# A change to a kernel

A Trainium2 kernel in Tile for eight cores. Each change is traced through the code before it is run; then its result is given, and at the end why.

## The inputs

From the reference program:

~~~python
kernel_name = 'mk_audio_tower_d1_tok_audfeat512_r4_164f15'
~~~

The reference program's inputs, by name, type and shape, before any split over the cores:

~~~text
x: bfloat16 [64, 512, 128]
L0_tok_W0: bfloat16 [128, 1024]
L0_tok_b0: bfloat16 [128]
L0_tok_pos0: bfloat16 [1, 127, 128]
L0_tok_W1: bfloat16 [128, 2048]
L0_tok_b1: bfloat16 [128]
L0_tok_pos1: bfloat16 [1, 63, 128]
L0_tok_W2: bfloat16 [128, 4096]
L0_tok_b2: bfloat16 [128]
L0_tok_pos2: bfloat16 [1, 31, 128]
L0_tok_scale_emb: bfloat16 [3, 128]
L0_attn_W_qkv: bfloat16 [128, 1536]
L0_attn_W_out: bfloat16 [512, 128]
L0_attn_b_out: bfloat16 [128]
L0_ffn_gate_w: bfloat16 [8, 128]
L0_ffn_gate_b: bfloat16 [8]
L0_ffn_sw1: bfloat16 [2, 512, 128]
L0_ffn_sb1: bfloat16 [2, 512]
L0_ffn_sw2: bfloat16 [2, 128, 512]
L0_ffn_sb2: bfloat16 [2, 128]
L0_ffn_rw1: bfloat16 [8, 512, 128]
L0_ffn_rb1: bfloat16 [8, 512]
L0_ffn_rw2: bfloat16 [8, 128, 512]
L0_ffn_rb2: bfloat16 [8, 128]
~~~

## The kernel

This version passes the check below.

~~~python
import numpy as np
import concourse.tile as tile
from concourse import mybir, bass
AX = ("core_a", "core_b", "hbm")
BF = mybir.dt.bfloat16
F32 = mybir.dt.float32
H16 = mybir.dt.float16
ALU = mybir.AluOpType
ACT = mybir.ActivationFunctionType
X = mybir.AxisListType.X
NT = 221
G = 4
GC = 2 * NT
SEG = [(0, 127, 4, 8), (127, 63, 8, 16), (190, 31, 16, 32)]
def input_shard_spec():
    return {"x": (AX, None, None)}
def kernel(tc, ins, outs):
    nc = tc.nc
    out = outs[0]
    PS = bass.MemoryType.PSUM
    from contextlib import ExitStack
    es = ExitStack()
    with es:
        cp = es.enter_context(tc.tile_pool(name="const", bufs=1))
        wk = es.enter_context(tc.tile_pool(name="work", bufs=2))
        zp = es.enter_context(tc.tile_pool(name="zp", bufs=4, space=PS))
        mp = es.enter_context(tc.tile_pool(name="mp", bufs=3, space=PS))
        rp = es.enter_context(tc.tile_pool(name="rp", bufs=1, space=PS))
        ident = nc.inline_tensor(np.eye(128, dtype=np.float32), name="ident_np")
        idb = cp.tile([128, 128], BF, name="idb")
        nc.gpsimd.dma_start(idb[:], ident[:])
        idh = cp.tile([128, 128], H16, name="idh")
        nc.vector.tensor_copy(idh[:], idb[:])
        mhalf = cp.tile([128, 4], F32, name="mhalf")
        nc.vector.memset(mhalf[:], -0.5)
        ones1 = cp.tile([1, 128], BF, name="ones1")
        nc.vector.memset(ones1[:], 1.0)
        xT = cp.tile([128, 1, 4096], BF, name="xT")
        WT = [cp.tile([128, 8 * 2 ** i, 128], BF, name=f"WT{i}") for i in range(3)]
        xf = ins["x"].rearrange("b t f -> (b t) f")
        nc.sync.dma_start_transpose(xT[:, :, 0:2048], xf[0:2048, :])
        for i in range(3):
            nc.sync.dma_start_transpose(WT[i][:], ins[f"L0_tok_W{i}"][:, :])
        xv = xT[:].rearrange("p o (b t) -> p (o b) t", t=512)
        posT = cp.tile([128, NT], F32, name="posT")
        for i, (o, n, s, T) in enumerate(SEG):
            pt = cp.tile([128, 128], BF, name=f"pt{i}")
            nc.gpsimd.dma_start(pt[:n, :], ins[f"L0_tok_pos{i}"][0, :, :])
            bs = cp.tile([128, 2], BF, name=f"bs{i}")
            nc.gpsimd.dma_start(bs[:, 0:1], ins[f"L0_tok_b{i}"][:].rearrange("(d o) -> d o", o=1))
            nc.gpsimd.dma_start(bs[:, 1:2], ins["L0_tok_scale_emb"][i, :].rearrange("(d o) -> d o", o=1))
            ps = mp.tile([128, 512], BF, name="mm")
            nc.tensor.transpose(ps[:, :n], pt[:n, :], idb[:n, :n])
            bsum = wk.tile([128, 1], F32, name="bsum")
            nc.vector.tensor_tensor(bsum[:], bs[:, 0:1], bs[:, 1:2], op=ALU.add)
            nc.vector.tensor_scalar(posT[:, o:o + n], ps[:, :n], bsum[:], None, op0=ALU.add)
        wqkv = cp.tile([128, 1536], BF, name="wqkv")
        nc.gpsimd.dma_start(wqkv[:], ins["L0_attn_W_qkv"][:, :])
        hT = cp.tile([128, 8, 256], H16, name="hT")
        nc.vector.memset(hT[:, :, NT:], 0.0)
        hTok = cp.tile([128, 8, 2, 128], H16, name="hTok")
        h2 = cp.tile([128, 8, 2, 128], F32, name="h2")
        fin = cp.tile([128, 8, 256], BF, name="fin")
        W1T = cp.tile([128, 10, 512], BF, name="W1T")
        W2T = cp.tile([128, 4, 10, 128], BF, name="W2T")
        b1T = cp.tile([128, 40], F32, name="b1T")
        gwT = cp.tile([128, 8], BF, name="gwT")
        gb = cp.tile([128, 8], BF, name="gb")
        sb2 = cp.tile([2, 128], BF, name="sb2")
        ones2 = cp.tile([2, 128], BF, name="ones2")
        rb2 = cp.tile([8, 128], BF, name="rb2")
        def load_ffn():
            nc.sync.dma_start_transpose(W1T[:, 0:2, :].rearrange("p e f -> p (e f)").unsqueeze(1), ins["L0_ffn_sw1"].rearrange("e f d -> (e f) d"))
            nc.sync.dma_start_transpose(W1T[:, 2:10, :].rearrange("p e f -> p (e f)").unsqueeze(1), ins["L0_ffn_rw1"].rearrange("e f d -> (e f) d"))
            nc.sync.dma_start_transpose(W2T[:, :, 0:2, :].rearrange("p c e d -> p c (e d)"), ins["L0_ffn_sw2"].rearrange("e d f -> (e d) f"))
            nc.sync.dma_start_transpose(W2T[:, :, 2:10, :].rearrange("p c e d -> p c (e d)"), ins["L0_ffn_rw2"].rearrange("e d f -> (e d) f"))
            b1n = cp.tile([40, 128], BF, name="b1n")
            nc.scalar.dma_start(b1n[0:8, :], ins["L0_ffn_sb1"].rearrange("e (c p) -> (e c) p", p=128))
            nc.scalar.dma_start(b1n[8:40, :], ins["L0_ffn_rb1"].rearrange("e (c p) -> (e c) p", p=128))
            ps = mp.tile([128, 512], BF, name="mm")
            nc.tensor.transpose(ps[:, :40], b1n[:], idb[:40, :40])
            nc.vector.tensor_copy(b1T[:], ps[:, :40])
            gwn = cp.tile([8, 128], BF, name="gwn")
            nc.scalar.dma_start(gwn[:], ins["L0_ffn_gate_w"][:, :])
            ps = mp.tile([128, 512], BF, name="mm")
            nc.tensor.transpose(ps[:, :8], gwn[:], idb[:8, :8])
            nc.vector.tensor_copy(gwT[:], ps[:, :8])
            nc.scalar.dma_start(gb[:], ins["L0_ffn_gate_b"].rearrange("(o d) -> o d", o=1).to_broadcast([128, 8]))
            nc.scalar.dma_start(sb2[:], ins["L0_ffn_sb2"][:, :])
            nc.vector.memset(ones2[:], 1.0)
            nc.scalar.dma_start(rb2[:], ins["L0_ffn_rb2"][:, :])
        def embed(H, step=4):
            for i, (o, n, s, T) in enumerate(SEG):
                ps = mp.tile([128, 512], F32, name="mm")
                for t in range(T):
                    nc.tensor.matmul(ps[:, :4 * n].rearrange("p (b n) -> p b n", b=4), WT[i][:, t, :],
                                     xv[:, 4 * H:4 * H + 4, t:t + s * (n - 1) + 1:s], start=t == 0, stop=t == T - 1)
                    if t % step == step - 1 and t < T - 1:
                        yield
                for g in range(2):
                    ov = hT[:, 4 * H + 2 * g:4 * H + 2 * g + 2, o:o + n]
                    iv = ps[:, 2 * g * n:2 * (g + 1) * n].rearrange("p (b n) -> p b n", b=2)
                    pv = posT[:, o:o + n].unsqueeze(1).to_broadcast([128, 2, n])
                    nc.vector.tensor_tensor(ov, iv, pv, op=ALU.add)
                yield
        def layernorm(src, dst, tag, n=4):
            st = wk.tile([128, 4, 6], F32, name="st" + tag)
            mv = wk.tile([128, 4, 2], F32, name="mv" + tag)
            for c in range(n):
                nc.vector.bn_stats(st[:, c, :], src[:, c, :])
            for c in range(n):
                nc.vector.bn_aggr(mv[:, c, :], st[:, c, :])
            rs = wk.tile([128, 4], F32, name="rs" + tag)
            nc.gpsimd.tensor_scalar(rs[:, :n], mv[:, :n, 1], 1e-5, None, op0=ALU.add)
            nc.gpsimd.tensor_tensor(rs[:, :n], rs[:, :n], mhalf[:, :n], op=ALU.pow)
            yield
            for c in range(n):
                nc.vector.tensor_scalar(dst[:, c, :], src[:, c, :], mv[:, c, 0:1], rs[:, c:c + 1], op0=ALU.subtract, op1=ALU.mult)
        def run(*gens):
            gens = [list_steps(x) for x in gens]
            pos = [0.0] * len(gens)
            live = [True] * len(gens)
            while any(live):
                k = min((i for i in range(len(gens)) if live[i]), key=lambda i: pos[i])
                try:
                    if len(gens[k]) > 2:
                        with tc.high_priority(offset=gens[k][2]):
                            next(gens[k][0])
                    else:
                        next(gens[k][0])
                    pos[k] += 1.0 / gens[k][1]
                except StopIteration:
                    live[k] = False
        def list_steps(x):
            return x
        def take(it, n):
            for _ in range(n):
                try:
                    yield next(it)
                except StopIteration:
                    return
        run((embed(0, 99), 3))
        wout = cp.tile([128, 4, 128], BF, name="wout")
        nc.gpsimd.dma_start(wout[:], ins["L0_attn_W_out"].rearrange("(c p) d -> p c d", p=128))
        bout = cp.tile([128, 128], BF, name="bout")
        nc.gpsimd.dma_start(bout[:], ins["L0_attn_b_out"].rearrange("(o d) -> o d", o=1).to_broadcast([128, 128]))
        NA = 4
        Abuf = [cp.tile([128, 8, 256], H16, name=f"A{i}") for i in range(NA)]
        for a in Abuf:
            nc.vector.memset(a[:], 0.0)
        k8 = np.arange(1, 9, dtype=np.float32)
        invk_np = nc.inline_tensor(np.tile(1.0 / k8, (128, 4)).astype(np.float32), name="invk_np")
        invk = cp.tile([128, 32], F32, name="invk")
        nc.gpsimd.dma_start(invk[:], invk_np[:])
        rst_np = nc.inline_tensor(np.tile((np.arange(8) != 0).astype(np.float32), (128, 4)), name="rst_np")
        rst = cp.tile([128, 32], F32, name="rst")
        nc.gpsimd.dma_start(rst[:], rst_np[:])
        def const(name, arr, dt):
            t = cp.tile(list(arr.shape), dt, name=name)
            src = nc.inline_tensor(np.ascontiguousarray(arr.astype(np.float32)), name=name + "_np")
            nc.gpsimd.dma_start(t[:], src[:])
            return t
        r128 = np.arange(128)
        tri = const("tri", r128[:, None] < r128[None, :], H16)
        iota16 = const("iota16", np.tile(np.arange(1, 17), (128, 1)), F32)
        hmask = const("hmask", -1.0 * ((r128[:, None] // 16) == (np.arange(512)[None, :] // 64)).reshape(128, 4, 128), F32)
        k16 = np.arange(16)
        invk16 = const("invk16", np.tile(1.0 / (k16 + 1), (128, 1)), F32)
        rst16 = const("rst16", np.tile(k16 != 0, (128, 1)), F32)
        ones128 = cp.tile([128, 128], H16, name="ones128")
        nc.vector.memset(ones128[:], 1.0)
        errA = cp.tile([128, 8, 16], F32, name="errA")
        errS = cp.tile([128, 8], F32, name="errS")
        c8b = [cp.tile([128, 2, 8, 8], F32, name=f"c8_{i}") for i in range(2)]
        ntb = [cp.tile([128, 2, 8], F32, name=f"nt_{i}") for i in range(2)]
        smb = [cp.tile([128, 2, 8], F32, name=f"sm8_{i}") for i in range(2)]
        Pzb = [cp.tile([128, 2, 4, 64], H16, name=f"Pz_{i}") for i in range(2)]
        for i in range(2):
            nc.gpsimd.memset(c8b[i][:], 0.0)
            nc.gpsimd.memset(ntb[i][:], -1.0)
            nc.gpsimd.memset(smb[i][:], 0.0)
            nc.gpsimd.memset(Pzb[i][:], 0.0)
        ebase = cp.tile([128, 32], F32, name="ebase")
        nc.gpsimd.memset(ebase[:], float(np.e))
        qkv = {}
        OTs = {}
        ATd = {}
        IM = (128, NT - 128)
        xnTs = {}
        lastT = [None]
        def tk(t, b0, nb):
            return t[:, b0:b0 + nb].rearrange("p b c d -> p (b c) d")
        def preA(g):
            hg = tk(hTok, 2 * g, 2)
            hTf = hT[:, 2 * g:2 * g + 2].rearrange("p b t -> p (b t)")
            if g == 0:
                pt = mp.tile([128, 512], H16, name="mm")
                for c in range(4):
                    nc.tensor.transpose(pt[:, c * 128:(c + 1) * 128], hTf[:, c * 128:(c + 1) * 128], idh[:])
                nc.scalar.copy(hg.rearrange("p c d -> p (c d)"), pt[:])
            else:
                nc.sync.dma_start_transpose(hg, hTf)
            yield
            xn = wk.tile([128, 4, 128], H16, name="xn")
            yield from layernorm(hg, xn[:], "1")
            nc.gpsimd.tensor_tensor(tk(h2, 2 * g, 2), hg, bout[:].unsqueeze(1).to_broadcast([128, 4, 128]), op=ALU.add)
            xnT = wk.tile([128, 512], H16, name="xnT")
            xnTs[g] = xnT
            if g == 0:
                pt = mp.tile([128, 512], H16, name="mm")
                for c in range(4):
                    nc.tensor.transpose(pt[:, c * 128:(c + 1) * 128], xn[:, c, :], idh[:])
                nc.scalar.copy(xnT[:], pt[:])
            else:
                for c in range(4):
                    lastT[0] = nc.sync.dma_start_transpose(xnT[:, c * 128:(c + 1) * 128].unsqueeze(1), xn[:, c, :])
            yield
        def preB(g):
            xnT = xnTs[g]
            qk = wk.tile([128, 8, GC], H16, name="qk")
            v = wk.tile([128, 2, 2, 512], H16, name="v")
            qkv[g] = (qk, v)
            work = [("q", c, 0) for c in (0, 4, 1, 5, 2, 6, 3, 7)] + [("v", b, jc) for b in range(2) for jc in range(2)]
            for i in range(0, 12, 2):
                for kind, c, jc in work[i:i + 2]:
                    ps = mp.tile([128, 512], F32, name="mm")
                    if kind == "q":
                        nc.tensor.matmul(ps[:, :GC].rearrange("p (b n) -> p b n", b=2), wqkv[:, c * 128:(c + 1) * 128], xnT[:].rearrange("p (b t) -> p b t", b=2)[:, :, :NT], start=True, stop=True)
                        nc.scalar.activation(qk[:, c, :], ps[:, :GC], ACT.Copy, scale=0.125 if c < 4 else 1.0)
                    else:
                        nc.tensor.matmul(ps[:IM[jc], :], xnT[:, c * 256 + jc * 128:c * 256 + jc * 128 + IM[jc]], wqkv[:, 1024:1536], start=True, stop=True)
                        nc.scalar.activation(v[:IM[jc], c, jc, :], ps[:IM[jc], :], ACT.Copy)
                yield
        def s1all():
            zs = {}
            def zmm(q):
                B, r = divmod(q, 4)
                it, quad = divmod(r, 2)
                g, b = divmod(B, 2)
                qk = qkv[g][0]
                im = IM[it]
                z = [zp.tile([128, 512], F32, name="z") for _ in range(2)]
                zs[q] = z
                for hp in range(2):
                    for par in range(2):
                        c = quad * 2 + hp
                        nc.tensor.matmul(z[par][:im, hp * NT:(hp + 1) * NT],
                                         qk[par * 64:par * 64 + 64, c, b * NT + it * 128:b * NT + it * 128 + im],
                                         qk[par * 64:par * 64 + 64, 4 + c, b * NT:(b + 1) * NT], start=True, stop=True)
            zmm(0)
            for q in range(32):
                B, r = divmod(q, 4)
                it, quad = divmod(r, 2)
                im = IM[it]
                A = Abuf[(2 * B + it) % NA]
                c8 = c8b[B % 2]
                nt = ntb[B % 2]
                sm8 = smb[B % 2]
                z = zs.pop(q)
                if q < 31:
                    zmm(q + 1)
                for par in range(2):
                    for hp in range(2):
                        nc.vector.max(c8[:im, it, quad * 4 + hp * 2 + par, :], z[par][:im, hp * NT:(hp + 1) * NT])
                q4 = slice(quad * 4, quad * 4 + 4)
                cs = wk.tile([128, 4, 8], F32, name="cs")
                csf = cs[:im].rearrange("p a b -> p (a b)")
                nc.vector.tensor_tensor_scan(csf, rst[:im], c8[:im, it, q4, :].rearrange("p a b -> p (a b)"), 0.0, op0=ALU.mult, op1=ALU.add)
                nc.vector.scalar_tensor_tensor(csf, csf, -1.0, invk[:im], op0=ALU.add, op1=ALU.mult)
                nc.vector.tensor_reduce(nt[:im, it, q4], cs[:im], axis=X, op=ALU.max, negate=True)
                yield
                for par in range(2):
                    for hp in range(2):
                        hh = quad * 4 + hp * 2 + par
                        nc.scalar.activation(A[:im, hh, :NT], z[par][:im, hp * NT:(hp + 1) * NT], ACT.Relu, bias=nt[:im, it, hh:hh + 1], accum_out=sm8[:im, it, hh:hh + 1])
                if quad == 1:
                    AT = wk.tile([128, 16, 128], H16, name="AT", bufs=4)
                    ir = 128 if it == 0 else 96
                    nc.sync.dma_start_transpose(AT[:, :, :ir], A[:ir].rearrange("p h j -> p (h j)"))
                    ATd.setdefault(B, []).append(AT)
                yield
        def s2(B):
            g, b = divmod(B, 2)
            qk, v = qkv[g]
            A2 = [Abuf[(2 * B + it) % NA] for it in range(2)]
            c8 = c8b[B % 2]
            nt = ntb[B % 2]
            Pz = Pzb[B % 2]
            fl = wk.tile([128, 2, 8], H16, name="fl")
            nc.vector.tensor_scalar(fl[:], smb[B % 2][:], 1.0001, None, op0=ALU.is_gt)
            pr_ = rp.tile([128, 512], F32, name="mm")
            nc.tensor.matmul(pr_[:, 0:8], tri[:], fl[:, 0, :], start=True, stop=True)
            nc.tensor.matmul(pr_[:, 8:16], tri[:], fl[:, 1, :], start=True, stop=False)
            nc.tensor.matmul(pr_[:, 8:16], ones128[:], fl[:, 0, :], start=False, stop=True)
            yield
            sid = errA[:, B]
            nc.vector.scalar_tensor_tensor(sid, pr_[:, 0:16], 1.0, fl[:].rearrange("p a b -> p (a b)"), op0=ALU.add, op1=ALU.mult)
            diag = Pz[:].rearrange("p i b x -> p (i b) x")
            dg = bass.AP(diag.tensor, diag.offset, [diag.ap[0], [64, 8], [48, 2], [1, 16]])
            Pc = wk.tile([128, 16, 16], H16, name="Pc")
            nc.vector.tensor_tensor(Pc[:], iota16[:].unsqueeze(1).to_broadcast([128, 16, 16]), sid.unsqueeze(2).to_broadcast([128, 16, 16]), op=ALU.is_equal)
            nc.gpsimd.tensor_copy(dg, Pc[:].rearrange("p (a b) x -> p a b x", b=2))
            yield
            pT = rp.tile([128, 512], H16, name="mm")
            for it in range(2):
                nc.tensor.transpose(pT[:, it * 128:(it + 1) * 128], Pc[:, it * 8:(it + 1) * 8, :].rearrange("p h x -> p (h x)"), idh[:])
            yield
            PT = wk.tile([128, 256], H16, name="PT")
            nc.scalar.copy(PT[:], pT[:, :256])
            R = rp.tile([128, 512], F32, name="mm")
            for it in range(2):
                for par in range(2):
                    for blk in range(4):
                        nc.tensor.matmul(R[blk * 32:blk * 32 + 32, :NT], Pz[:IM[it], it, blk, par * 32:par * 32 + 32], A2[it][:IM[it], blk * 2 + par, :NT],
                                         start=(it == 0 and par == 0), stop=(it == 1 and par == 1), skip_group_check=True, tile_position=(0, blk * 32))
            yield
            c16 = wk.tile([128, 16], F32, name="c16")
            z2 = wk.tile([128, NT], F32, name="z2")
            nc.vector.max(c16[:, 0:8], R[:, :NT])
            nc.vector.match_replace(z2[:], c16[:, 0:8], R[:, :NT], -1e30)
            nc.vector.max(c16[:, 8:16], z2[:])
            yield
            cs2 = wk.tile([128, 16], F32, name="cs2")
            nc.vector.tensor_tensor_scan(cs2[:], rst16[:], c16[:], 0.0, op0=ALU.mult, op1=ALU.add)
            nc.vector.scalar_tensor_tensor(cs2[:], cs2[:], -1.0, invk16[:], op0=ALU.add, op1=ALU.mult)
            delta = wk.tile([128, 1], F32, name="delta")
            nc.vector.tensor_reduce(delta[:], cs2[:], axis=X, op=ALU.max)
            nc.vector.tensor_scalar(delta[:], delta[:], 0.0, None, op0=ALU.max)
            nc.gpsimd.tensor_tensor(errS[:, B:B + 1], c16[:, 15:16], delta[:], op=ALU.subtract)
            Rm = wk.tile([128, 256], H16, name="Rm")
            nc.vector.tensor_scalar(Rm[:, :NT], R[:, :NT], delta[:], None, op0=ALU.min)
            yield
            pR = rp.tile([128, 512], H16, name="mm")
            for jc in range(2):
                nc.tensor.transpose(pR[:IM[jc], jc * 128:(jc + 1) * 128], Rm[:, jc * 128:jc * 128 + IM[jc]], idh[:])
            yield
            RT = wk.tile([128, 256], H16, name="RT")
            nc.scalar.copy(RT[:, :128], pR[:, :128])
            nc.scalar.copy(RT[:IM[1], 128:], pR[:IM[1], 128:256])
            yield
            pO = rp.tile([128, 512], F32, name="mm")
            for jc in range(2):
                for blk in range(4):
                    nc.tensor.matmul(pO[blk * 32:blk * 32 + 32, :128], RT[:IM[jc], jc * 128 + blk * 32:jc * 128 + blk * 32 + 32], v[:IM[jc], b, jc, blk * 128:(blk + 1) * 128],
                                     start=jc == 0, stop=jc == 1, skip_group_check=True, tile_position=(0, blk * 32))
            yield
            Ou = wk.tile([128, 128], F32, name="Ou")
            nc.scalar.copy(Ou[:], pO[:, :128])
            Oc = wk.tile([128, 4, 128], H16, name="Oc")
            nc.gpsimd.tensor_tensor(Oc[:], Ou[:].unsqueeze(1).to_broadcast([128, 4, 128]), hmask[:], op=ALU.mult)
            yield
            ATs = ATd[B]
            OT = wk.tile([128, 4, NT], H16, name="OT")
            for p2 in range(2):
                ps = mp.tile([128, 512], F32, name="mm")
                for pp in range(2):
                    pr = p2 * 2 + pp
                    nc.tensor.matmul(ps[:, pp * NT:(pp + 1) * NT], Oc[:, pr, :], PT[:, :NT], start=True, stop=False, skip_group_check=True)
                    for it in range(2):
                        im = IM[it]
                        for jc in range(2):
                            jn = IM[jc]
                            for par in range(2):
                                h = pr * 2 + par
                                nc.tensor.matmul(ps[par * 64:par * 64 + 64, pp * NT + it * 128:pp * NT + it * 128 + im],
                                                 v[:jn, b, jc, h * 64:(h + 1) * 64], ATs[it][:jn, h * 2 + jc, :im],
                                                 start=False, stop=jc == 1, skip_group_check=True)
                yield
                nc.vector.tensor_copy(OT[:, p2 * 2:p2 * 2 + 2, :], ps[:, :2 * NT].rearrange("p (a n) -> p a n", a=2))
            ps = mp.tile([128, 512], F32, name="mm")
            outproj(ps, OT)
            yield
            for c in range(2):
                nc.vector.tensor_tensor(h2[:IM[c], B, c], ps[:IM[c], c * 128:(c + 1) * 128], h2[:IM[c], B, c], op=ALU.add)
        def outproj(ps, OT):
            for c in range(2):
                for k in range(4):
                    nc.tensor.matmul(ps[:IM[c], c * 128:(c + 1) * 128], OT[:, k, c * 128:c * 128 + IM[c]], wout[:, k, :], start=k == 0, stop=k == 3)
        heads = {}
        def head(key, src, nb):
            nC = 2 * nb
            xn = wk.tile([128, 4, 128], H16, name="xn2")
            yield from layernorm(src, xn[:], "2", nC)
            yield
            pt = mp.tile([128, 512], H16, name="mm")
            for c in range(nC):
                nc.tensor.transpose(pt[:, c * 128:(c + 1) * 128], xn[:, c, :], idh[:])
            yield
            xT2 = wk.tile([128, 512], H16, name="xT2")
            nc.vector.tensor_copy(xT2[:, :nC * 128], pt[:, :nC * 128])
            yield
            pg = mp.tile([128, 512], F32, name="mm")
            for c in range(nC):
                nc.tensor.matmul(pg[:, c * 8:(c + 1) * 8], xT2[:, c * 128:(c + 1) * 128], gwT[:], start=True, stop=True)
            yield
            lg = wk.tile([128, nC, 8], F32, name="lg" + str(nb))
            nc.vector.tensor_tensor(lg[:], pg[:, :nC * 8].rearrange("p (c e) -> p c e", e=8), gb[:].unsqueeze(1).to_broadcast([128, nC, 8]), op=ALU.add)
            m8 = wk.tile([128, nC, 8], F32, name="m8" + str(nb))
            for c in range(nC):
                nc.vector.max(m8[:, c, :], lg[:, c, :])
            ex = wk.tile([128, nC, 8], F32, name="ex" + str(nb))
            nc.vector.tensor_tensor(ex[:], lg[:], m8[:, :, 0:1].to_broadcast([128, nC, 8]), op=ALU.subtract)
            nc.scalar.activation(ex[:], ex[:], ACT.Tanh, scale=0.5)
            yield
            den = wk.tile([128, nC, 8], F32, name="den" + str(nb))
            nc.vector.tensor_scalar(den[:], ex[:], -1.0, 1.0, op0=ALU.mult, op1=ALU.add)
            nc.vector.reciprocal(den[:], den[:])
            nc.vector.scalar_tensor_tensor(ex[:], ex[:], 1.0, den[:], op0=ALU.add, op1=ALU.mult)
            sm = wk.tile([128, nC], F32, name="sm" + str(nb))
            nc.vector.tensor_reduce(sm[:], ex[:], axis=X, op=ALU.add)
            nc.vector.reciprocal(sm[:], sm[:])
            mk = wk.tile([128, nC, 8], F32, name="mk" + str(nb))
            nc.vector.tensor_tensor(mk[:], lg[:], m8[:, :, 1:2].to_broadcast([128, nC, 8]), op=ALU.is_ge)
            nc.vector.tensor_tensor(ex[:], ex[:], mk[:], op=ALU.mult)
            cwt = wk.tile([128, nC, 8], F32, name="cwt" + str(nb))
            nc.vector.tensor_tensor(cwt[:], ex[:], sm[:].unsqueeze(2).to_broadcast([128, nC, 8]), op=ALU.mult)
            cwb = wk.tile([128, nC, 8], BF, name="cwb" + str(nb))
            nc.vector.tensor_copy(cwb[:], cwt[:])
            yield
            pcw = mp.tile([128, 512], BF, name="mm")
            for c in range(nC):
                nc.tensor.transpose(pcw[:8, c * 128:(c + 1) * 128], cwb[:, c, :], idb[:])
            yield
            cwT = wk.tile([8, 512], BF, name="cwT")
            nc.vector.tensor_copy(cwT[:, :nC * 128], pcw[:8, :nC * 128])
            heads[key] = (xT2, cwt, cwT)
            yield
        def body(key, h2g, fing, nb, wide):
            xT2, cwt, cwT = heads[key]
            nC = 2 * nb
            xv2 = xT2[:, :nb * 256].rearrange("p (b t) -> p b t", b=nb)[:, :, :NT]
            acc = wk.tile([128, 4, 128], F32, name="acc")
            hrs = {}
            pend = []
            def w1(e, half):
                if half == 0:
                    hrs[e] = wk.tile([128, 4, GC], H16, name="hr", bufs=3)
                hr = hrs[e]
                for c in (2 * half, 2 * half + 1):
                    ps = (zp if wide[0] else mp).tile([128, 512], F32, name="z" if wide[0] else "mm")
                    nc.tensor.matmul(ps[:, :nb * NT].rearrange("p (b n) -> p b n", b=nb), W1T[:, e, c * 128:(c + 1) * 128], xv2, start=True, stop=True)
                    nc.scalar.activation(hr[:, c, :nb * NT], ps[:, :nb * NT], ACT.Gelu, bias=b1T[:, e * 4 + c:e * 4 + c + 1])
            def w2(ps, es_, cs):
                for c in cs:
                    cm = IM[c % 2]
                    o = ps[:cm, c * 128:(c + 1) * 128]
                    first = True
                    if es_[0] == 0:
                        nc.tensor.matmul(o, ones2[:, :cm], sb2[:], start=True, stop=False)
                        nc.tensor.matmul(o, cwT[:, c * 128:c * 128 + cm], rb2[:], start=False, stop=False)
                        first = False
                    for ee in es_:
                        for k in range(4):
                            nc.tensor.matmul(o, hrs[ee][:, k, c // 2 * NT + c % 2 * 128:c // 2 * NT + c % 2 * 128 + cm], W2T[:, k, ee, :], start=first, stop=(ee == es_[-1] and k == 3))
                            first = False
            def comb(ps, e):
                if e == 1:
                    pv = ps[:].rearrange("p (b c d) -> p b c d", c=2, d=128)
                    av = acc[:].rearrange("p (b c) d -> p b c d", c=2)
                    hv = h2g.rearrange("p (b c) d -> p b c d", c=2)
                    for c in range(2):
                        nc.vector.tensor_tensor(av[:IM[c], :nb, c], pv[:IM[c], :nb, c], hv[:IM[c], :, c], op=ALU.add)
                else:
                    for c in range(nC):
                        cm = IM[c % 2]
                        dst = acc[:cm, c, :] if e < 9 else fing[:cm, c // 2, c % 2 * 128:c % 2 * 128 + 128]
                        nc.vector.scalar_tensor_tensor(dst, ps[:cm, c * 128:(c + 1) * 128], cwt[:cm, c, e - 2:e - 1], acc[:cm, c, :], op0=ALU.mult, op1=ALU.add)
            ps = None
            for e in range(11):
                if ps is not None:
                    comb(ps, e - 2)
                    ps = None
                if e < 10:
                    w1(e, 0)
                    yield
                    w1(e, 1)
                if e >= 2:
                    ps = mp.tile([128, 512], F32, name="mm")
                    w2(ps, [0, 1] if e == 2 else [e - 1], range(nC))
                yield
            comb(ps, 9)
        nc.gpsimd.memset(fin[:, :, 128:], 0.0)
        run((preA(0), 3))
        run((preB(0), 7))
        nc.sync.dma_start_transpose(xT[:, :, 2048:], xf[2048:, :])
        E1 = embed(1)
        def drain(gen):
            for _ in gen:
                pass
        def slow():
            invf = wk.tile([128, 224], F32, name="invf", bufs=1)
            inv_np = nc.inline_tensor(np.tile(1.0 / np.arange(1, 225), (128, 1)).astype(np.float32), name="invf_np")
            nc.sync.dma_start(invf[:], inv_np[:])
            with tc.For_i(0, G, 1) as gi:
                hg = hTok[:, bass.ds(gi * 2, 2)].rearrange("p b c d -> p (b c) d")
                h2g = h2[:, bass.ds(gi * 2, 2)].rearrange("p b c d -> p (b c) d")
                fing = fin[:, bass.ds(gi * 2, 2)]
                xn = wk.tile([128, 4, 128], H16, name="xn")
                drain(layernorm(hg, xn[:], "1"))
                nc.gpsimd.tensor_tensor(h2g, hg, bout[:].unsqueeze(1).to_broadcast([128, 4, 128]), op=ALU.add)
                xnT = wk.tile([128, 512], H16, name="xnT")
                pt = mp.tile([128, 512], H16, name="mm")
                for c in range(4):
                    nc.tensor.transpose(pt[:, c * 128:(c + 1) * 128], xn[:, c, :], idh[:])
                nc.scalar.copy(xnT[:], pt[:])
                xnTs["s"] = xnT
                drain(preB("s"))
                qk, v = qkv["s"]
                for b in range(2):
                    OT = wk.tile([128, 4, NT], H16, name="OT")
                    ATs = []
                    for it in range(2):
                        im = IM[it]
                        zc = wk.tile([128, 8, 256], F32, name="zc", tag="every")
                        cf = wk.tile([128, 8, 256], F32, name="cf", tag="every")
                        def zquad(quad):
                            z = [zp.tile([128, 512], F32, name="z") for _ in range(2)]
                            for hp in range(2):
                                for par in range(2):
                                    c = quad * 2 + hp
                                    nc.tensor.matmul(z[par][:im, hp * NT:(hp + 1) * NT],
                                                     qk[par * 64:par * 64 + 64, c, b * NT + it * 128:b * NT + it * 128 + im],
                                                     qk[par * 64:par * 64 + 64, 4 + c, b * NT:(b + 1) * NT], start=True, stop=True)
                            return z
                        for quad in range(2):
                            z = zquad(quad)
                            for hp in range(2):
                                for par in range(2):
                                    nc.scalar.copy(zc[:im, quad * 4 + hp * 2 + par, :NT], z[par][:im, hp * NT:(hp + 1) * NT])
                        with tc.For_i(0, 28, 1) as r:
                            for h in range(8):
                                m = wk.tile([128, 8], F32, name="m8s")
                                nc.vector.max(m[:im], zc[:im, h, :NT])
                                nc.vector.match_replace(zc[:im, h, :NT], m[:im], zc[:im, h, :NT], -1e30)
                                nc.vector.tensor_copy(cf[:im, h, bass.ds(r * 8, 8)], m[:im])
                        ntf = wk.tile([128, 8], F32, name="ntf")
                        for h in range(8):
                            nc.vector.tensor_tensor_scan(cf[:im, h, :224], ones128[:im, 0:1].to_broadcast([im, 224]), cf[:im, h, :224], 0.0, op0=ALU.mult, op1=ALU.add)
                            nc.vector.scalar_tensor_tensor(cf[:im, h, :224], cf[:im, h, :224], -1.0, invf[:im], op0=ALU.add, op1=ALU.mult)
                        nc.vector.tensor_reduce(ntf[:im], cf[:im, :, :224], axis=X, op=ALU.max, negate=True)
                        A = Abuf[it]
                        for quad in range(2):
                            z = zquad(quad)
                            for h in range(4):
                                hh = quad * 4 + h
                                nc.scalar.activation(A[:im, hh, :NT], z[h % 2][:im, h // 2 * NT:(h // 2 + 1) * NT], ACT.Relu, bias=ntf[:im, hh:hh + 1])
                        AT = wk.tile([128, 16, 128], H16, name="AT", bufs=4)
                        ATs.append(AT)
                        for q in range(4):
                            pt = mp.tile([128, 512], H16, name="mm")
                            for j in range(4):
                                hj = q * 4 + j
                                nc.tensor.transpose(pt[:, j * 128:j * 128 + im], A[:im, hj // 2, hj % 2 * 128:hj % 2 * 128 + 128], idh[:im, :im])
                            nc.vector.tensor_copy(AT[:, q * 4:q * 4 + 4, :im], pt[:].rearrange("p (a i) -> p a i", a=4)[:, :, :im])
                    for p2 in range(2):
                        ps = mp.tile([128, 512], F32, name="mm")
                        for pp in range(2):
                            pr = p2 * 2 + pp
                            for it in range(2):
                                im = IM[it]
                                for jc in range(2):
                                    jn = IM[jc]
                                    for par in range(2):
                                        h = pr * 2 + par
                                        nc.tensor.matmul(ps[par * 64:par * 64 + 64, pp * NT + it * 128:pp * NT + it * 128 + im],
                                                         v[:jn, b, jc, h * 64:(h + 1) * 64], ATs[it][:jn, h * 2 + jc, :im],
                                                         start=jc == 0, stop=jc == 1, skip_group_check=True)
                        nc.vector.tensor_copy(OT[:, p2 * 2:p2 * 2 + 2, :], ps[:, :2 * NT].rearrange("p (a n) -> p a n", a=2))
                    ps = mp.tile([128, 512], F32, name="mm")
                    outproj(ps, OT)
                    for c in range(2):
                        nc.vector.tensor_tensor(h2g[:IM[c], 2 * b + c], ps[:IM[c], c * 128:(c + 1) * 128], h2g[:IM[c], 2 * b + c], op=ALU.add)
                drain(head("s", h2g, 2))
                drain(body("s", h2g, fing, 2, [True]))
        if True:
            S1 = s1all()
            W = [False]
            U = [(0, 2), (2, 2), (4, 2), (6, 1), (7, 1)]
            F = {}
            def hd(u):
                b0, nb = U[u]
                yield from head(u, tk(h2, b0, nb), nb)
                F[u] = body(u, tk(h2, b0, nb), fin[:, b0:b0 + nb], nb, W)
            def chain(*gens):
                for x in gens:
                    yield from x() if callable(x) else x
            for k in range(9):
                jobs = []
                if k == 8:
                    W[0] = True
                if k < 8:
                    jobs.append((take(S1, 8), 8))
                if k >= 1:
                    jobs.append((s2(k - 1), 15))
                if k == 0:
                    def late():
                        for _ in range(4):
                            yield
                        yield from preA(1)
                    jobs.append((late(), 7))
                if k <= 1:
                    jobs.append((take(E1, 7 + 99 * k), 7))
                if k % 2 == 0 and 2 <= k <= 4:
                    jobs.append((preA((k + 2) // 2), 3))
                if k % 2 == 1 and k < 7:
                    jobs.append((preB((k + 1) // 2), 9))
                if k in (3, 5, 7):
                    f = (k - 3) // 2
                    jobs.append((chain(hd(f), lambda f=f: take(F[f], 8 if k == 7 else 5)), 17 if k == 7 else 14))
                if k in (4, 6):
                    jobs.append((take(F[(k - 4) // 2], 11), 11))
                if k in (5, 7):
                    jobs.append((F[(k - 5) // 2], 7))
                if k == 8:
                    jobs.append((F[2], 14))
                    jobs.append((chain(hd(3), lambda: take(F[3], 3)), 14))
                run(*jobs)
                if k == 0:
                    with tc.issue_after(lastT[0].ins):
                        load_ffn()
            run((hd(4), 9), (F[3], 18))
            run((F[4], 21))
        eb = wk.tile([128, 2], F32, name="eb")
        nc.vector.tensor_reduce(eb[:, 0:1], errA[:].rearrange("p a b -> p (a b)"), axis=X, op=ALU.max)
        nc.vector.tensor_scalar(eb[:, 0:1], eb[:, 0:1], 16.5, None, op0=ALU.is_gt)
        nc.vector.tensor_reduce(eb[:, 1:2], errS[:], axis=X, op=ALU.max)
        ebh = wk.tile([128, 1], H16, name="ebh")
        nc.vector.scalar_tensor_tensor(ebh[:], eb[:, 1:2], 0.0, eb[:, 0:1], op0=ALU.is_gt, op1=ALU.max)
        pe_ = mp.tile([128, 512], F32, name="mm")
        nc.tensor.matmul(pe_[:, 0:1], ones128[:], ebh[:], start=True, stop=True)
        nc.vector.tensor_copy(fin[96:128, 7, 128:129], pe_[96:128, 0:1])
        ov = out.rearrange("(r b) t d -> r (b t) d", r=8)
        def publish(u):
            b0, nb = U[u]
            every = wk.tile([128, 8, nb * 256], BF, name=f"every{nb}", tag="every")
            with tc.collective(replica_groups=[list(range(8))], shared_outs=[every[:]], sems=1) as cc:
                inc = cc.remote_dma_broadcast_einops(every[:], fin[:, b0:b0 + nb].rearrange("p b f -> p (b f)"), remote_sem=cc.sems[0], repeat="R p f -> S p R f")
                cc.wait_inc(cc.sems[0], inc, acquire=[every[:]])
            for c in range(2 * nb):
                cm = IM[c % 2]
                r0 = (b0 + c // 2) * NT + c % 2 * 128
                nc.sync.dma_start(ov[:, r0:r0 + cm, :].rearrange("r p d -> p r d"), every[:cm, :, c * 128:(c + 1) * 128])
            return every
        for u in range(len(U)):
            every = publish(u)
        fmax = wk.tile([128, 1], F32, name="fmax")
        nc.vector.tensor_reduce(fmax[96:128], every[96:128, :, 128], axis=X, op=ALU.max)
        ei = wk.tile([128, 1], mybir.dt.int32, name="ei")
        nc.vector.tensor_copy(ei[96:128], fmax[96:128])
        flag = nc.values_load(ei[96:97, 0:1], min_val=0, max_val=128)
        with tc.If(flag > 0):
            slow()
            for u in range(len(U)):
                publish(u)
~~~

## The check

Each version is built for the chip and then run in the instruction-level simulator with its race detector on. The run must end, and the outputs must be finite and agree with the reference within bounds. A version can fail by a data race, a semaphore race, a deadlock, NaN or inf, wrong values, a read of memory that it has not written, or a refusal by the build. The simulator fills memory that was never written with NaN and refuses most reads of bytes that still belong to an earlier tile. Tile gives a tile its slot at its first write; tiles of one tag take their slots in the order in which the code first writes them, while other ready work may be reordered; a deadlock over slots is found when the kernel is built.

## Change 1, to the kernel above

~~~diff
--- before.py
+++ after.py
@@ -163,7 +163,7 @@
         r128 = np.arange(128)
         tri = const("tri", r128[:, None] < r128[None, :], H16)
         iota16 = const("iota16", np.tile(np.arange(1, 17), (128, 1)), F32)
-        hmask = const("hmask", -1.0 * ((r128[:, None] // 16) == (np.arange(512)[None, :] // 64)).reshape(128, 4, 128), F32)
+        hmask = const("hmask", -1.0 * (((r128[:, None] // 16) % 2) == (r128[None, :] // 64)), F32)
         k16 = np.arange(16)
         invk16 = const("invk16", np.tile(1.0 / (k16 + 1), (128, 1)), F32)
         rst16 = const("rst16", np.tile(k16 != 0, (128, 1)), F32)
@@ -344,10 +344,8 @@
                     nc.tensor.matmul(pO[blk * 32:blk * 32 + 32, :128], RT[:IM[jc], jc * 128 + blk * 32:jc * 128 + blk * 32 + 32], v[:IM[jc], b, jc, blk * 128:(blk + 1) * 128],
                                      start=jc == 0, stop=jc == 1, skip_group_check=True, tile_position=(0, blk * 32))
             yield
-            Ou = wk.tile([128, 128], F32, name="Ou")
-            nc.scalar.copy(Ou[:], pO[:, :128])
-            Oc = wk.tile([128, 4, 128], H16, name="Oc")
-            nc.gpsimd.tensor_tensor(Oc[:], Ou[:].unsqueeze(1).to_broadcast([128, 4, 128]), hmask[:], op=ALU.mult)
+            Oc = wk.tile([128, 128], H16, name="Oc")
+            nc.vector.tensor_tensor(Oc[:], pO[:, :128], hmask[:], op=ALU.mult)
             yield
             ATs = ATd[B]
             OT = wk.tile([128, 4, NT], H16, name="OT")
@@ -355,7 +353,7 @@
                 ps = mp.tile([128, 512], F32, name="mm")
                 for pp in range(2):
                     pr = p2 * 2 + pp
-                    nc.tensor.matmul(ps[:, pp * NT:(pp + 1) * NT], Oc[:, pr, :], PT[:, :NT], start=True, stop=False, skip_group_check=True)
+                    nc.tensor.matmul(ps[:, pp * NT:(pp + 1) * NT], Oc[pr * 32:pr * 32 + 32, :], PT[pr * 32:pr * 32 + 32, :NT], start=True, stop=False, skip_group_check=True, tile_position=(pr * 32, 0))
                     for it in range(2):
                         im = IM[it]
                         for jc in range(2):
~~~

### Trace

1. The diff by hunk:
   - `hmask` shrinks from [128, 4, 128] to [128, 128] F32, with a new mask expression.
   - `Ou` (ScalarE copy) and the GpSimd multiply go. `Oc` becomes [128, 128] H16, written by one VectorE multiply that reads `pO` in PSUM (pool `rp`, tag "mm").
   - The first matmul of each pair uses 32 rows of `Oc` and `PT` with `tile_position=(pr * 32, 0)`, into the same `ps` columns.

2. Mask value. The old mask was -1 where p//16 equals (pr·128 + col)//64 = 2pr + col//64. For pr=0 that is rows 0-15 for col<64 and 16-31 for col≥64. For pr=1 it is rows 32-47 and 48-63; for pr=3 it is 96-111 and 112-127. The new mask is -1 where (p//16)%2 equals col//64. Row 40: 2%2=0, so col<64. Row 120: 7%2=1, so col≥64. Inside rows 32pr to 32pr+31 the two agree, and outside them the old stationary operand was zero. Dropping those rows removes only zero terms. The sign stays -1.

3. Does `PT` have the matching rows? `Pc[:, it*8:(it+1)*8, :]` flattened as (h x) puts h·16+x on the partition after the transpose. Heads 2pr and 2pr+1 are rows 32pr to 32pr+31. `nc.scalar.copy(PT[:], pT[:, :256])` writes all 128 rows and 256 columns before the read of 221. `pO[blk*32:...]` holds v columns `blk*128:(blk+1)*128`, so pair blk sits on rows 32·blk, as the slice wants.

4. Is every byte of the new PSUM read written? The blk loop covers quadrants 0-31, 32-63, 64-95 and 96-127, each 128 columns, with jc=0 start and jc=1 accumulate. All of `pO[:, :128]` is defined, so no NaN meets a zero in the mask.

5. VectorE operand legality. One tensor input is PSUM (`pO`) and one is SBUF (`hmask`); the output is SBUF H16. The Trainium skill's PSUM page allows at most one PSUM tensor input, which holds. There is only one SBUF tensor input, so the unequal-quadrant hang has no first party. GpSimd no longer takes part. The shapes are [128,128] on all three. The value rounded to H16 is the same fp32 product as before.

6. Ordering of the replacement. Removing `Ou` removes the ScalarE-to-GpSimd wait. The new writer of `Oc` and its PE reader are tracked through the tile. `pO` is the sole slot of `rp`; the next first write there is `pr_` of the next `s2`, which waits for the VectorE read instead of the ScalarE read. That read depends on the `pO` matmuls, which depend on `RT`, `Rm` and `v`; none depends on the next `rp` tile. No slot cycle appears.

7. New matmul geometry. Stationary is [32,128], moving is [32,221], output is [128,221], start partitions are 0, 32, 64, 96. Row positions equal the operands' start partitions and column position 0 equals the output start, as the skill's TensorE page requires at 0/32/64/96. For pr=3, `Oc[96:128]` with (96, 0) stays inside 128 rows. Both operands are H16.

8. Do different row tiles meet in one bank? The skill's PSUM page warns of a collision for two row tiles of one tiling mode. In p2=0, the row-0 tile writes columns 0-220, then eight matmuls with K=128 or 93 write the same bank, then the row-32 tile writes 221-441. The neighbours of each 32-row tile in this bank occupy all four row groups: v[:128] fully, and v[:93] reaches rows 64-92, thus groups 0-2. Hence rows 32-63 overlap either. For p2=1, row 96 comes after a K=93 matmul: do rows 96-127 escape it? A 32-row granularity would give groups 0-2, disjoint from group 3. Tile heights are 32, 64 or 128, so K=93 runs as a 128-row tile; with that the overlap holds. This is the tightest point.

9. Mixed heights in one bank also occur in `w2`: `ones2[:, :cm]` with K=2, `cwT` with K=8, then K=128, accumulating together, so a 32-row tile feeding a full-height group computes as intended.

10. Accumulation bits. The pp=0 start sets all its columns on four quadrants, and the later `start=False` matmuls add. The pp=1 start clears the bank's bits, but pp=0 has had its last add, and its data stays. Columns end at 442 of 512.

11. Space falls: `hmask` by 1536 bytes, `Oc` by 768 bytes per slot, and `Ou` vanishes. The slow path uses neither `Oc` nor `hmask`.

12. Forecast: the algebra is identical and the waits are regenerated. The riskiest access is the (96, 0) matmul into the bank just written by a K=93 matmul; the full-height tile of the latter closes it. A pass is expected.

Verdict before the run: it passes the check (chance of passing: 85 in 100).

### Result

The version failed with a data race.

~~~text
concourse.bass_interp.WorkerRaceCondition: Worker process crashed during simulation: 1 (exit code 1), 2 (exit code 1), 3 (exit code 1), 4 (exit code 1), 5 (exit code 1), 6 (exit code 1), 7 (exit code 1), 8 (exit code 1)
Worker 1 raised bass_rust.PsumBankConflict: PSUM bank conflict (core 0): PE WRITE(mm_695) and the earlier PE WRITE(mm_695) both use PSUM bank 6, partitions 0-31, and nothing orders them: the earlier instruction is PE instruction #426 and engine PE is only synchronized with PE instructions through #424. PSUM collision: two Tensor Engine matmuls from different row tiles (stationary operands at SBUF partitions 0 and 32, tiling mode 32x128) write the same PSUM bank quadrant (partitions 0-127 and 0-127) without ordering. The PE array runs different row tiles of one tiling mode concurrently; on trn2 [cut]
Prior Instruction I-696 :  PE Matmult out=[dt.float32@mm_695_set:[[512, 128], [1, 221]]] in=[dt.float16@PT_570_set:[[256, 32], [1, 221]], dt.float16@Oc_688_set:[[128, 32], [1, 128]]] start_tensor_calc=True stop_tensor_calc=False tile_size=(32, 128) tile_position=(0, 0) ldweights=False  layer=timed_kernel
Current Instruction I-705 :  PE Matmult out=[dt.float32@mm_695_set+221:[[512, 128], [1, 221]]] in=[dt.float16@PT_570_set+8192:[[256, 32], [1, 221]], dt.float16@Oc_688_set+4096:[[128, 32], [1, 128]]] start_tensor_calc=True stop_tensor_calc=False tile_size=(32, 128) tile_position=(32, 0) ldweights=False  layer=timed_kernel
Prior Instruction Traceback:
File "kernel.py", line 615, in kernel
run(*jobs)
File "kernel.py", line 130, in run
next(gens[k][0])
File "kernel.py", line 356, in s2
nc.tensor.matmul(ps[:, pp * NT:(pp + 1) * NT], Oc[pr * 32:pr * 32 + 32, :], PT[pr * 32:pr * 32 + 32, :NT], start=True, stop=False, skip_group_check=True, tile_position=(pr * 32, 0))
~~~

## Trying a fix

The message names I-696 and I-705, both writing `mm_695` in PSUM bank 6. I-696 is `pr=0`: `Oc` rows 0-31, position (0, 0), columns from 0. I-705 is `pr=1`: `Oc` rows 32-63, position (32, 0), columns from 221. The changed slices `Oc[pr * 32:pr * 32 + 32, :]` and `PT[pr * 32:pr * 32 + 32, :NT]` made two row tiles of mode 32x128; `ps`, shared by both `pp`, puts them in one bank. Step 8 let the eight matmuls between them count as order; the detector knows PE only through #424, before #426. The message is cut after "on trn2". A repair must give each row tile its own bank, with its own read before the slot is reused. `pr=2` and `pr=3` (rows 64 and 96) repeat the slip, and the same loop mends them. Returning to K=128 would undo the change.

~~~diff
--- before.py
+++ after.py
@@ -351,6 +351,6 @@
             OT = wk.tile([128, 4, NT], H16, name="OT")
             for p2 in range(2):
-                ps = mp.tile([128, 512], F32, name="mm")
                 for pp in range(2):
+                    ps = mp.tile([128, 512], F32, name="mm")
                     pr = p2 * 2 + pp
                     nc.tensor.matmul(ps[:, pp * NT:(pp + 1) * NT], Oc[pr * 32:pr * 32 + 32, :], PT[pr * 32:pr * 32 + 32, :NT], start=True, stop=False, skip_group_check=True, tile_position=(pr * 32, 0))
@@ -364,6 +364,6 @@
                                                  v[:jn, b, jc, h * 64:(h + 1) * 64], ATs[it][:jn, h * 2 + jc, :im],
                                                  start=False, stop=jc == 1, skip_group_check=True)
+                    nc.vector.tensor_copy(OT[:, pr, :], ps[:, pp * NT:(pp + 1) * NT])
                 yield
-                nc.vector.tensor_copy(OT[:, p2 * 2:p2 * 2 + 2, :], ps[:, :2 * NT].rearrange("p (a n) -> p a n", a=2))
             ps = mp.tile([128, 512], F32, name="mm")
             outproj(ps, OT)
~~~

Each `mm` tile now meets one 32-row tile. Reuse of its slot waits for the VectorE copy, which waits for the last matmul of that tile. Four tiles replace two per `s2`, still from three slots, and each copy is emitted before the next tile, so no cycle over slots is added. The number of yields stays. What remains is a possible objection to rows 32, 64 or 96 beside full-height matmuls in one bank; I-696 met such neighbours without a report. Chance of passing: 85 in 100.

The patched version passed the check.

The run confirms that one `ps` per `pr` satisfies the detector; the patched version was not run on a chip. The patch cures the fault, since no two row tiles of the 32-row mode share a bank without a VectorE read between them. A bank for each row tile is one repair and not, as the try says, the only one: an explicit order between the two writes would also meet the rule. The patch keeps all of the change. It gives up the shared two-pair tile: each `s2` now takes four `mm` slots and four copies there, where two served before, and no copy waits behind the `yield`.

## Why change 1 failed

The Trainium skill's PSUM page gives the rule: two TensorE writes from different row tiles of one tiling mode may not meet in one bank × quadrant unless something orders them. Queue order does not count as that order. Before the change the first matmul of each pair had K=128, so it filled all the rows, and no second row tile existed in `ps`.

The same page measured such writes on trn2 as error 1004, or silently wrong sums at 1-2 columns. Whether the full-height matmuls between would keep these two apart on a chip was not run.

The trace in hindsight. Step 8 went wrong. It asked the right question, quoted the right warning and then closed it with "with that the overlap holds": full-height neighbours were assumed to order the two 32-row tiles. Completion in program order is not the ordering that the rule asks for across row tiles, and Tile adds nothing to queue order between two TensorE writes to one bank of one tile with no other engine's access between them. Step 12 repeats the error and names (96, 0) after K=93 as the riskiest access, when the pair at 0 and 32 fails first.

Step 9 offered passing code as support. The K=2 and K=8 matmuls in `w2` start at partition 0, as do the K=128 ones, so no two tiles at different rows in one mode arise there.

The patched version keeps these full-height neighbours beside each 32-row tile and passes. The fault lay in the two row positions in one `ps`, not in the mixed heights.

To carry over. When a change splits a matmul's contraction into row tiles, list the row position and tile height of every write to each PSUM tile. Two different row positions in one mode may not write the same bank and quadrant without an explicit order; matmuls in between do not supply it for the detector.
